# Attention stage: the instructions that stand between the waits and the work in the Pool scaling and Vector bias steps

A Trainium2 kernel in raw Bass, reviewed for correctness before it was run.

## The reference

~~~python
import numpy as np
import jax
import jax.numpy as jnp
def _softmax(x, axis=-1):
    return jax.nn.softmax(x, axis=axis)
def _gelu(x):
    return jax.nn.gelu(x, approximate=True)
def _silu(x):
    return jax.nn.silu(x)
def _sigmoid(x):
    return jax.nn.sigmoid(x)
def _layernorm(x, axis=-1, eps=1e-05):
    m = jnp.mean(x, axis=axis, keepdims=True)
    v = jnp.var(x, axis=axis, keepdims=True)
    return (x - m) / jnp.sqrt(v + eps)
def _scatter_add(tgt, idx, src, axis=0):
    return tgt.at[idx].add(src)
def _segment_sum(src, seg, n):
    return jax.ops.segment_sum(src, seg, n)
kernel_name = 'mk_cond_resid_d2_seqx_r2_30b40a'
def setup_inputs(seed: int=0):
    np.random.seed(seed)
    _w = jnp.asarray
    def _rec_inputs():
        import jax
        import jax.numpy as jnp
        _rk = jax.random.key(seed)
        x = -0.0002928 + 1 * jax.random.normal(jax.random.fold_in(_rk, 1), (8, 512, 512), jnp.float32)
        _lenS = 512 - jax.random.randint(jax.random.fold_in(_rk, 7), (8,), 0, max(1, 512 // 4) + 1, jnp.int32)
        _lenS2 = 512 - jax.random.randint(jax.random.fold_in(_rk, 8), (8,), 0, max(1, 512 // 4) + 1, jnp.int32)
        fside_16xSxS_0 = -5.72187e-05 + 0.999849 * jax.random.normal(jax.random.fold_in(_rk, 11), (16, 512, 512), jnp.float32)
        cond_64 = -0.0265395 + 0.99382 * jax.random.normal(jax.random.fold_in(_rk, 13), (8, 64), jnp.float32)
        _validS = jnp.arange(512)[None, :] < _lenS[:, None]
        _validS2 = jnp.arange(512)[None, :] < _lenS2[:, None]
        _causal = jnp.tril(jnp.ones((512, 512), dtype=bool))
        mask_BxS_bk0 = jnp.logical_not(jnp.broadcast_to(_validS[:, :], (8, 512)))
        return (x, fside_16xSxS_0, cond_64, mask_BxS_bk0)
    x, fside_16xSxS_0, cond_64, mask_BxS_bk0 = _rec_inputs()
    def _L0_cond_setup():
        import jax, jax.numpy as jnp
        import numpy as np
        B, N, DIM, H, DH = (2, 1024, 512, 16, 64)
        INNER = H * DH
        EPS = 1e-05
        def layernorm(x, g):
            mean = jnp.mean(x, axis=-1, keepdims=True)
            var = jnp.var(x, axis=-1, keepdims=True)
            return (x - mean) * jax.lax.rsqrt(var + EPS) * g
        key = jax.random.key(seed)
        ks = jax.random.split(key, 10)
        x = jax.random.normal(ks[0], (B, N, DIM), dtype=jnp.float32)
        attn_bias = jax.random.normal(ks[1], (H, N, N), dtype=jnp.float32)
        mask = jax.random.randint(ks[2], (B, N), 0, 2).astype(bool)
        g_in = jnp.ones((DIM,), dtype=jnp.float32)
        null_attn_bias = jax.random.normal(ks[3], (H,), dtype=jnp.float32)
        null_kv = jax.random.normal(ks[4], (2, DH), dtype=jnp.float32)
        Wq = jax.random.normal(ks[5], (DIM, INNER), dtype=jnp.float32) * 0.02
        Wkv = jax.random.normal(ks[6], (DIM, 2 * DH), dtype=jnp.float32) * 0.02
        Wo = jax.random.normal(ks[7], (INNER, DIM), dtype=jnp.float32) * 0.02
        g_out = jnp.ones((DIM,), dtype=jnp.float32)
        return {'x': x, 'attn_bias': attn_bias, 'mask': mask, 'g_in': g_in, 'null_attn_bias': null_attn_bias, 'null_kv': null_kv, 'Wq': Wq, 'Wkv': Wkv, 'Wo': Wo, 'g_out': g_out}
    _L0_cond_all = _L0_cond_setup()
    _L0_cond_in = {k: v for k, v in _L0_cond_all.items() if k in ('g_in', 'null_attn_bias', 'Wq', 'Wkv', 'Wo', 'g_out')}
    del _L0_cond_all
    def _L1_cond_setup():
        import jax, jax.numpy as jnp
        import numpy as np
        B, S, H = (4, 1024, 512)
        E = 8
        M = 256
        K = 2
        N_SHARED = 2
        SM = M * N_SHARED
        G = 64
        GE_TEMP = 1.0
        ALPHA = 0.001
        SEQ_AUX = True
        NORM_TOPK = True
        COS_TEMP = 0.78
        CONS_ALPHA = 0.01
        LEAKY_SLOPE = 0.01
        EPS_COS = 1e-08
        def _leaky(x):
            return jnp.where(x >= 0, x, LEAKY_SLOPE * x)
        def _moe_forward(hidden_states, g, wt, wg, w_gate, w_up, w_down, sw_gate, sw_up, sw_down):
            b, s, h = hidden_states.shape
            x = hidden_states.reshape(-1, h)
            T = x.shape[0]
            logits_h = x @ wt.T
            logits_g = g @ wg.T
            logits_g = jnp.repeat(logits_g, s, axis=0)
            logits = (logits_h + logits_g / GE_TEMP) / (1.0 + 1.0 / GE_TEMP)
            scores = jax.nn.softmax(logits, axis=-1)
            topk_w, topk_idx = jax.lax.top_k(scores, K)
            if K > 1 and NORM_TOPK:
                topk_w = topk_w / (topk_w.sum(-1, keepdims=True) + 1e-20)
            onehot = jax.nn.one_hot(topk_idx.reshape(b, s * K), E, dtype=jnp.float32)
            ce = onehot.sum(1) / (s * K / E)
            aux_loss = (ce * scores.reshape(b, s, E).mean(1)).sum(1).mean() * ALPHA
            gp = _leaky(jnp.einsum('th,ehm->etm', x, w_gate))
            up = jnp.einsum('th,ehm->etm', x, w_up)
            y_all = jnp.einsum('etm,emh->eth', gp * up, w_down)
            y_sel = y_all[topk_idx, jnp.arange(T)[:, None], :]
            y = (y_sel * topk_w[..., None]).sum(1).reshape(b, s, h)
            p = _leaky(hidden_states @ sw_gate) * (hidden_states @ sw_up) @ sw_down
            y = y + p
            num = jnp.sum(y * p, -1)
            den = jnp.maximum(jnp.linalg.norm(y, axis=-1), EPS_COS) * jnp.maximum(jnp.linalg.norm(p, axis=-1), EPS_COS)
            closs = CONS_ALPHA * jnp.mean(num / den / (1.0 + COS_TEMP))
            return (y, aux_loss + closs)
        key = jax.random.key(seed)
        ks = jax.random.split(key, 12)
        sh = 1.0 / np.sqrt(H)
        sm = 1.0 / np.sqrt(M)
        ssm = 1.0 / np.sqrt(SM)
        sg = 1.0 / np.sqrt(G)
        return {'hidden_states': jax.random.normal(ks[0], (B, S, H), jnp.float32), 'g': jax.random.normal(ks[1], (B, G), jnp.float32), 'wt': jax.random.uniform(ks[2], (E, H), jnp.float32, -sh, sh), 'wg': jax.random.uniform(ks[3], (E, G), jnp.float32, -sg, sg), 'w_gate': jax.random.uniform(ks[4], (E, H, M), jnp.float32, -sh, sh), 'w_up': jax.random.uniform(ks[5], (E, H, M), jnp.float32, -sh, sh), 'w_down': jax.random.uniform(ks[6], (E, M, H), jnp.float32, -sm, sm), 'sw_gate': jax.random.uniform(ks[7], (H, SM), jnp.float32, -sh, sh), 'sw_up': jax.random.uniform(ks[8], (H, SM), jnp.float32, -sh, sh), 'sw_down': jax.random.uniform(ks[9], (SM, H), jnp.float32, -ssm, ssm)}
    _L1_cond_all = _L1_cond_setup()
    _L1_cond_in = {k: v for k, v in _L1_cond_all.items() if k in ('wt', 'wg', 'w_gate', 'w_up', 'w_down', 'sw_gate', 'sw_up', 'sw_down')}
    del _L1_cond_all
    return {'x': x, 'fside_16xSxS_0': fside_16xSxS_0, 'cond_64': cond_64, 'mask_BxS_bk0': mask_BxS_bk0, 'L0_cond_g_in': _L0_cond_in['g_in'], 'L0_cond_null_attn_bias': _L0_cond_in['null_attn_bias'], 'L0_cond_Wq': _L0_cond_in['Wq'], 'L0_cond_Wkv': _L0_cond_in['Wkv'], 'L0_cond_Wo': _L0_cond_in['Wo'], 'L0_cond_g_out': _L0_cond_in['g_out'], 'L1_cond_wt': _L1_cond_in['wt'], 'L1_cond_wg': _L1_cond_in['wg'], 'L1_cond_w_gate': _L1_cond_in['w_gate'], 'L1_cond_w_up': _L1_cond_in['w_up'], 'L1_cond_w_down': _L1_cond_in['w_down'], 'L1_cond_sw_gate': _L1_cond_in['sw_gate'], 'L1_cond_sw_up': _L1_cond_in['sw_up'], 'L1_cond_sw_down': _L1_cond_in['sw_down']}
def reference(x, fside_16xSxS_0, cond_64, mask_BxS_bk0, L0_cond_g_in, L0_cond_null_attn_bias, L0_cond_Wq, L0_cond_Wkv, L0_cond_Wo, L0_cond_g_out, L1_cond_wt, L1_cond_wg, L1_cond_w_gate, L1_cond_w_up, L1_cond_w_down, L1_cond_sw_gate, L1_cond_sw_up, L1_cond_sw_down):
    import jax
    import jax.numpy as jnp
    def _L0_cond_ref(x, attn_bias, mask, g_in, null_attn_bias, null_kv, Wq, Wkv, Wo, g_out):
        import jax, jax.numpy as jnp
        import numpy as np
        B, N, DIM, H, DH = (2, 1024, 512, 16, 64)
        INNER = H * DH
        EPS = 1e-05
        def layernorm(x, g):
            mean = jnp.mean(x, axis=-1, keepdims=True)
            var = jnp.var(x, axis=-1, keepdims=True)
            return (x - mean) * jax.lax.rsqrt(var + EPS) * g
        b, n, _ = x.shape
        scale = DH ** (-0.5)
        xn = layernorm(x, g_in)
        q = (xn @ Wq).reshape(b, n, H, DH).transpose(0, 2, 1, 3) * scale
        kv = xn @ Wkv
        k, v = (kv[..., :DH], kv[..., DH:])
        nk = jnp.broadcast_to(null_kv[0], (b, 1, DH))
        nv = jnp.broadcast_to(null_kv[1], (b, 1, DH))
        k = jnp.concatenate([nk, k], axis=1)
        v = jnp.concatenate([nv, v], axis=1)
        sim = jnp.einsum('bhid,bjd->bhij', q, k)
        null_col = jnp.broadcast_to(null_attn_bias[:, None, None], (H, n, 1))
        bias = jnp.concatenate([null_col, attn_bias], axis=-1)
        sim = sim + bias
        neg = -jnp.finfo(sim.dtype).max
        j = n + 1
        causal_mask = jnp.triu(jnp.ones((n, j), dtype=bool), k=j - n + 1)
        sim = jnp.where(causal_mask, neg, sim)
        mask_p = jnp.pad(mask, ((0, 0), (1, 0)), constant_values=True)
        sim = jnp.where(mask_p[:, None, None, :], sim, neg)
        attn = jax.nn.softmax(sim, axis=-1)
        out = jnp.einsum('bhij,bjd->bhid', attn, v)
        out = out.transpose(0, 2, 1, 3).reshape(b, n, INNER)
        out = out @ Wo
        return layernorm(out, g_out)
    def _L1_cond_ref(hidden_states, g, wt, wg, w_gate, w_up, w_down, sw_gate, sw_up, sw_down):
        import jax, jax.numpy as jnp
        import numpy as np
        B, S, H = (4, 1024, 512)
        E = 8
        M = 256
        K = 2
        N_SHARED = 2
        SM = M * N_SHARED
        G = 64
        GE_TEMP = 1.0
        ALPHA = 0.001
        SEQ_AUX = True
        NORM_TOPK = True
        COS_TEMP = 0.78
        CONS_ALPHA = 0.01
        LEAKY_SLOPE = 0.01
        EPS_COS = 1e-08
        def _leaky(x):
            return jnp.where(x >= 0, x, LEAKY_SLOPE * x)
        def _moe_forward(hidden_states, g, wt, wg, w_gate, w_up, w_down, sw_gate, sw_up, sw_down):
            b, s, h = hidden_states.shape
            x = hidden_states.reshape(-1, h)
            T = x.shape[0]
            logits_h = x @ wt.T
            logits_g = g @ wg.T
            logits_g = jnp.repeat(logits_g, s, axis=0)
            logits = (logits_h + logits_g / GE_TEMP) / (1.0 + 1.0 / GE_TEMP)
            scores = jax.nn.softmax(logits, axis=-1)
            topk_w, topk_idx = jax.lax.top_k(scores, K)
            if K > 1 and NORM_TOPK:
                topk_w = topk_w / (topk_w.sum(-1, keepdims=True) + 1e-20)
            onehot = jax.nn.one_hot(topk_idx.reshape(b, s * K), E, dtype=jnp.float32)
            ce = onehot.sum(1) / (s * K / E)
            aux_loss = (ce * scores.reshape(b, s, E).mean(1)).sum(1).mean() * ALPHA
            gp = _leaky(jnp.einsum('th,ehm->etm', x, w_gate))
            up = jnp.einsum('th,ehm->etm', x, w_up)
            y_all = jnp.einsum('etm,emh->eth', gp * up, w_down)
            y_sel = y_all[topk_idx, jnp.arange(T)[:, None], :]
            y = (y_sel * topk_w[..., None]).sum(1).reshape(b, s, h)
            p = _leaky(hidden_states @ sw_gate) * (hidden_states @ sw_up) @ sw_down
            y = y + p
            num = jnp.sum(y * p, -1)
            den = jnp.maximum(jnp.linalg.norm(y, axis=-1), EPS_COS) * jnp.maximum(jnp.linalg.norm(p, axis=-1), EPS_COS)
            closs = CONS_ALPHA * jnp.mean(num / den / (1.0 + COS_TEMP))
            return (y, aux_loss + closs)
        y, _ = _moe_forward(hidden_states, g, wt, wg, w_gate, w_up, w_down, sw_gate, sw_up, sw_down)
        return y
    x = x + _L0_cond_ref(x, fside_16xSxS_0, mask_BxS_bk0, L0_cond_g_in, L0_cond_null_attn_bias, cond_64, L0_cond_Wq, L0_cond_Wkv, L0_cond_Wo, L0_cond_g_out)
    x = x + _L1_cond_ref(x, cond_64, L1_cond_wt, L1_cond_wg, L1_cond_w_gate, L1_cond_w_up, L1_cond_w_down, L1_cond_sw_gate, L1_cond_sw_up, L1_cond_sw_down)
    return x
_drawn_inputs = setup_inputs
def setup_inputs(seed=0):
    import zlib
    import numpy as np
    out = dict(_drawn_inputs(seed))
    spreads = {'L0_cond_g_in': (1.0, 0.2), 'L0_cond_g_out': (1.0, 0.2)}
    factors = {}
    for name, (base, spread) in spreads.items():
        noise = np.random.default_rng([zlib.crc32(name.encode()), seed]).standard_normal(out[name].shape)
        drawn = base * np.exp(spread * noise) if base else spread * noise
        out[name] = jnp.asarray(drawn.astype(out[name].dtype))
    for name, factor in factors.items():
        out[name] = (out[name] * factor).astype(out[name].dtype)
    return out
~~~

## The kernel before

This version passed the check below.

Parts that the change does not touch are left out, as marked.

~~~python
import concourse.bass as bass
from concourse import mybir
from contextlib import ExitStack
F32 = mybir.dt.float32
F32R = mybir.dt.float32r
I32 = mybir.dt.int32
U8 = mybir.dt.uint8
U32 = mybir.dt.uint32
ALU = mybir.AluOpType
ACT = mybir.ActivationFunctionType
AX = mybir.AxisListType
P = 128
B, S, D = 8, 512, 512
H, DH = 16, 64
INNER = H * DH
TB = S // P
T = B * TB
DC = D // P
IC = INNER // P
E, M, TOPK = 8, 256, 2
SM = 2 * M
SC = SM // P
MC = M // P
G = 64
SLOT_TILES = T * TOPK + E
EPS = 1e-5
TINY = 1e-20
LEAK = 0.01
MASKED = 2.0 ** 120
BANK = 512
HALF = H // 2
AHEAD = 2
CK = [AHEAD + P * (i + 1) for i in range(TB)]
BIAS_AT = [H * sum(CK[:i]) for i in range(TB)]
PLACES = 3
EW = DC * 2 * M + MC * D
EARLY_B = 2
def build(nc, x, fside, cond, mask, g_in, null_bias, Wq, Wkv, Wo, g_out,
          wt, wg, w_gate, w_up, w_down, sw_gate, sw_up, sw_down, out):
    dram = {
        "q_hi": nc.dram_tensor("q_hi_d", (B, INNER, S), F32, kind="Internal").ap(),
        "q_lo": nc.dram_tensor("q_lo_d", (B, INNER, S), F32, kind="Internal").ap(),
        "k_hi": nc.dram_tensor("k_hi_d", (B, DH, S), F32, kind="Internal").ap(),
        "k_lo": nc.dram_tensor("k_lo_d", (B, DH, S), F32, kind="Internal").ap(),
        "mask": nc.dram_tensor("mask_d", (1, B * S), F32, kind="Internal").ap(),
        "oT": nc.dram_tensor("oT_d", (T, P, INNER), F32, kind="Internal").ap(),
        "x1": nc.dram_tensor("x1_d", (B * S, D), F32, kind="Internal").ap(),
        "w_hi": nc.dram_tensor("w_hi_d", (E, P, EW), F32, kind="Internal").ap(),
        "w_lo": nc.dram_tensor("w_lo_d", (E, P, EW), F32, kind="Internal").ap(),
        "ys": nc.dram_tensor("ys_d", (SLOT_TILES * P, D), F32, kind="Internal").ap(),
    }
    with ExitStack() as ctx:
        psum = ctx.enter_context(nc.psum_tensor("psum", [P, 8 * BANK], F32))
        ident = ctx.enter_context(nc.sbuf_tensor("ident", [P, P], F32))
        pow_half = ctx.enter_context(nc.sbuf_tensor("pow_half", [P, TB], F32))
        eps = ctx.enter_context(nc.sbuf_tensor("eps", [P, TB], F32))
        spare = {eng: ctx.enter_context(nc.sbuf_tensor(f"spare_{eng}", [1, TB], F32)) for eng in ("dve", "pool")}
        constants_set = ctx.enter_context(nc.semaphore("constants_set"))
        stage_constants(nc, ident, pow_half, eps, constants_set)
        logits = ctx.enter_context(nc.sbuf_tensor("logits", [P, T, E], F32))
        route = {
            "weights": ctx.enter_context(nc.sbuf_tensor("top_weights", [P, TOPK, T], F32)),
            "slots": ctx.enter_context(nc.sbuf_tensor("slots", [P, TOPK, T], I32)),
            "tokens": ctx.enter_context(nc.sbuf_tensor("slot_tokens", [P, SLOT_TILES], I32)),
            "experts": ctx.enter_context(nc.sbuf_tensor("tile_experts", [1, SLOT_TILES], I32)),
            "ends": ctx.enter_context(nc.sbuf_tensor("expert_ends", [1, E], I32)),
        }
        wo_x1 = ctx.enter_context(nc.sbuf_tensor("wo_x1", [P, IC * D], F32))
        wo_stage = wo_x1[:].rearrange("p (c n) -> p c n", c=IC)
        x1 = [wo_x1[:, i * TB * D:(i + 1) * TB * D].rearrange("p (t d) -> p t d", t=TB) for i in range(2)]
        x1_loaded = [ctx.enter_context(nc.semaphore(f"x1_loaded{i}")) for i in range(2)]
        wo_loaded = ctx.enter_context(nc.semaphore("wo_loaded"))
        with ExitStack() as attention:
            resident = attention.enter_context(nc.sbuf_tensor("resident", [P, BIAS_AT[-1] + H * CK[-1]], F32))
            values = attention.enter_context(nc.sbuf_tensor("values", [P, B, TB, DH], F32))
            null_value = attention.enter_context(nc.sbuf_tensor("null_value", [P, DH], F32))
            stage_project(nc, x, fside, cond, mask, g_in, null_bias, Wq, Wkv, dram, psum, resident, wo_x1, ident,
                          pow_half, eps, spare, values, null_value)
            stage_attend(nc, cond, w_gate, w_up, w_down, dram, psum, resident, ident, spare, values, Wo, wo_stage,
                         wo_loaded)
        shared = {half: [ctx.enter_context(nc.sbuf_tensor(f"shared_{half}{n}", [P, DC, SM], F32R)) for n in range(3)]
                  for half in ("hi", "lo")}
        stage_output(nc, x, cond, wo_stage, wo_loaded, g_out, wt, wg, sw_gate, sw_up, sw_down, shared, dram, psum,
                     ident, pow_half, eps, spare, logits, x1, x1_loaded)
        partial = ctx.enter_context(nc.sbuf_tensor("partial", [P, EARLY_B * TB, D], F32))
        with ExitStack() as held:
            experts = held.enter_context(nc.sbuf_tensor("expert_weights", [P, PLACES * 2 * EW], F32R))
            experts_loaded = [held.enter_context(nc.semaphore(f"experts_loaded{i}")) for i in range(PLACES)]
            stage_route(nc, dram, psum, ident, logits, shared, route, experts, experts_loaded, x1, x1_loaded, partial)
            stage_experts(nc, dram, psum, ident, spare, experts, experts_loaded, route, x1, x1_loaded)
        stage_shared(nc, dram, psum, ident, spare, shared, route, x1, x1_loaded, partial, out)
def load_x1(eng, dram, x1, b, k, x1_loaded):
    eng.dma_start(x1[k][:], dram["x1"][bass.ds(b * S, S), :].rearrange("(t p) d -> p t d", p=P)
# ... lines 94 to 101 left out
def bias_of(resident, i, h):
    at = BIAS_AT[i] + h * CK[i]
    return resident[:, at:at + CK[i]]
def stage_constants(nc, ident, pow_half, eps, constants_set):
    with nc.Block() as block:
        @block.gpsimd
        def _(pool):
            pool.memset(ident[:], 0.0).then_inc(constants_set, 1)
            pool.memset(pow_half[:], -0.5).then_inc(constants_set, 1)
            pool.memset(eps[:], EPS).then_inc(constants_set, 1)
            pool.wait_ge(constants_set, 3)
            pool.affine_select(out=ident[:], in_=ident[:], compare_op=ALU.not_equal, fill=1.0, base=0,
                               pattern=[[-1, P]], channel_multiplier=1).then_inc(constants_set, 1)
def stage_project(nc, x, fside, cond, mask, g_in, null_bias, Wq, Wkv, dram, psum, resident, wo_x1, ident, pow_half,
                  eps, spare, values, null_value):
    with ExitStack() as ctx:
        def sb(name, shape, dt=F32):
            return ctx.enter_context(nc.sbuf_tensor(name, shape, dt))
        def sem(name):
            return ctx.enter_context(nc.semaphore(name))
# ... lines 122 to 153 left out
        NP = IC + 1
# ... lines 155 to 157 left out
        SMALL = 16 * 4
        EARLY, LATE = 1, 4
        AT_FIRST = (3, 5)
# ... lines 161 to 201 left out
        def _(pool):
# ... lines 203 to 212 left out
            def negate_biases(i):
# ... lines 214 to 216 left out
                pool.tensor_scalar(out=tile[:, :, AHEAD:CK[i]], in0=tile[:, :, AHEAD:CK[i]], scalar1=-1.0, scalar2=1.0,
                                   op0=ALU.mult, op1=ALU.mult).then_inc(bias_ready, 1)
                pool.tensor_scalar(out=tile[:, :, 0], in0=null_bias_sb[:], scalar1=-1.0, scalar2=1.0,
                                   op0=ALU.mult, op1=ALU.mult).then_inc(bias_ready, 1)
                pool.memset(tile[:, :, 1], MASKED).then_inc(bias_ready, 1)
                pool.wait_ge(bias_ready, 4 * i + 3)
# ... lines 223 to 233 left out
        def _(dve):
# ... lines 235 to 237 left out
            def measure(b):
# ... lines 239 to 241 left out
                for t in range(TB):
                    dve.wait_ge(ln_stats, TB * b + t + 1)
                    dve.memset(spare["dve"][:, t:t + 1], 0.0)
                    dve.bn_aggr(moments[:, t, :], stats[:, t, :]).then_inc(ln_moments, 1)
            def shift_and_scale(b):
                dve.wait_ge(ln_moments, TB * b + TB)
                dve.wait_ge(ln_rstd, b + 1)
                for t in range(TB):
                    dve.tensor_scalar(out=xin[:, t, :], in0=xin[:, t, :], scalar1=moments[:, t, 0:1],
                                      scalar2=rstd[:, t:t + 1], op0=ALU.subtract, op1=ALU.mult).then_inc(xn_ready, 1)
            def split_low(b, k, chunks):
                for c in chunks:
                    dve.wait_ge(xT_hi_ready, DC * b + c + 1)
                    dve.scalar_tensor_tensor(out=xT_lo[k][:, c, :], in0=x_bank[c % 2], scalar=g_col[:, c:c + 1],
                                             in1=xT_hi[k][:, c, :].bitcast(F32), op0=ALU.mult, op1=ALU.subtract
                                             ).then_inc(xT_lo_ready, 1)
            def lower_q(b, ns):
                for n in ns:
                    dve.wait_ge(q_hi_ready, IC * b + n + 1)
                    dve.scalar_tensor_tensor(out=q_lo[:, n % 2, :], in0=proj_bank[n % 4], scalar=-float(DH) ** -0.5,
                                             in1=q_hi[:, n % 2, :].bitcast(F32), op0=ALU.mult, op1=ALU.subtract
                                             ).then_inc(q_lo_ready, 1)
            def lower_k(b):
# ... lines 265 to 296 left out
            dve.wait_ge(loaded, SMALL)
            dve.tensor_scalar(out=mask_out[:], in0=mask_in, scalar1=-MASKED, scalar2=MASKED, op0=ALU.mult,
                              op1=ALU.add).then_inc(mask_ready, 1)
            split_low(0, 0, range(DC))
# ... lines 301 to 376 left out
        def _(pe):
            def transpose_x(b, chunks):
                pe.wait_ge(xn_ready, TB * b + TB)
                for c in chunks:
                    if not (isinstance(b, int) and b == 0 and c < 2):
                        pe.wait_ge(xT_lo_ready, DC * b + c - 1)
                    for t in range(TB):
                        last = pe.transpose(x_bank[c % 2][:, t * P:(t + 1) * P], xin[:, t, c * P:(c + 1) * P], ident[:])
                    last.then_inc(xT_full, 1)
            def transpose_v(b):
                pe.wait_ge(kv_copied, 2 * b + 2)
                pe.wait_ge(v_copied, b)
                for t in range(TB):
                    last = pe.transpose(v_bank[:, t * P:(t + 1) * P], kv_out[:, t * P:(t + 1) * P], ident[:])
                last.then_inc(vT_full, 1)
            def project(b, k):
# ... lines 393 to 412 left out
                        hi, lo = wq_hi[:, :, n * P:(n + 1) * P], wq_lo[:, :, n * P:(n + 1) * P]
                    else:
                        hi, lo = wkv_hi[:], wkv_lo[:]
                    out = proj_bank[n % 4]
                    for c in range(DC):
                        pe.matmul(out, hi[:, c, :], xT_hi[k][:, c, :], start=(c == 0), stop=False)
                        pe.matmul(out, hi[:, c, :], xT_lo[k][:, c, :], start=False, stop=False)
                        last = pe.matmul(out, lo[:, c, :], xT_hi[k][:, c, :], start=False, stop=(c == DC - 1))
                    last.then_inc(proj_full, 1)
            transpose_x(0, range(DC))
            for b in range(3):
                project(b, b % 2)
            with pe.Fori(1, (B - 2) // 2) as g:
                for i in range(2):
                    project(2 * g + 1 + i, 1 - i)
            project(B - 1, 1)
            transpose_v(B - 1)
def stage_attend(nc, cond, w_gate, w_up, w_down, dram, psum, resident, ident, spare, values, Wo, wo_stage,
                 wo_loaded):
    ORDER = (3, 0, 2, 1)
    RING, LEAD, QUAD = 16, 10, 4
    with ExitStack() as ctx:
        def sb(name, shape, dt=F32):
            return ctx.enter_context(nc.sbuf_tensor(name, shape, dt))
        def sem(name):
            return ctx.enter_context(nc.semaphore(name))
        queries = [sb(f"queries{i}", [P, 2, S], F32R) for i in range(2)]
        queries1 = [sb(f"queries_and_ones{i}", [P, 2, S], F32R) for i in range(2)]
        keys = sb("keys", [P, 2, AHEAD + S], F32R)
        keys1 = sb("keys_lo_and_mask", [P, 2, AHEAD + S], F32R)
        scores = [sb(f"scores{i}", [P, AHEAD + S]) for i in range(4)]
        null_key = sb("null_key", [P, 1])
        lowest = sb("lowest", [P, 4])
        probs = [sb(f"probs{i}", [P, AHEAD + S]) for i in range(RING)]
        probsT = [sb(f"probsT{i}", [P, 10 * P]) for i in range(2)]
        sums, rsums = sb("sums", [P, RING]), sb("rsums", [P, RING])
        v_now = sb("v_now", [P, TB * DH])
        null_col = sb("null_col", [P, 1])
        o_out = [sb(f"o_out{i}", [P, S]) for i in range(2)]
        w_in = [sb(f"w_in{i}", [P, D]) for i in range(2)]
        w_hi, w_lo = [sb(f"w_hi{i}", [P, D], F32R) for i in range(2)], [sb(f"w_lo{i}", [P, D], F32R) for i in range(2)]
        w_loaded, w_stored = [sem(f"w_loaded{i}") for i in range(2)], [sem(f"w_stored{i}") for i in range(2)]
        w_hi_ready, w_lo_ready = sem("w_hi_ready"), sem("w_lo_ready")
        queries_loaded = [sem(f"queries_loaded{i}") for i in range(2)]
        keys_loaded = sem("keys_loaded")
        null_loaded, null_split = sem("null_loaded"), sem("null_split")
        ones_set, keys_cleared = sem("ones_set"), sem("keys_cleared")
        scores_full, scores_biased = sem("scores_full"), sem("scores_biased")
        probs_ready, probsT_full = sem("probs_ready"), sem("probsT_full")
        probsT_even, probsT_odd = sem("probsT_even"), sem("probsT_odd")
        rsums_ready, probs_scaled = sem("rsums_ready"), sem("probs_scaled")
        bias_begun, scaling_begun = sem("bias_begun"), sem("scaling_begun")
        v_ready, bursts_weighed, o_ready = sem("v_ready"), sem("bursts_weighed"), sem("o_ready")
        o_stored = [sem(f"o_stored{i}") for i in range(2)]
        CUT = AHEAD + 2 * P
        UB = TB * H
        NH = H // 2
        UH = 2 * TB
        QB = UB // QUAD
        GB = 2 * NH
        WC = DC + MC
        LOADS = [(2, 2, 1)[k // 2] * 16 for k in range(WC)]
        PASSES = [(queries, keys[:].rearrange("p b n -> p (b n)")), (queries1, keys1[:].rearrange("p b n -> p (b n)"))]
        def tile_of(n):
            return ORDER[n % UH // 2]
        def head_of(n):
            return n // UH * 2 + n % 2
        banks_of, holder, before, at = [], [None] * 4, [], 0
        for n in range(4 * UH):
            taken = [at, at + 1] if tile_of(n) == TB - 1 else [at]
            held = [holder[k] for k in taken if holder[k] is not None]
            before.append(n - max(held) if held else None)
            for k in taken:
                holder[k] = n
            banks_of.append(at)
            at = (at + len(taken)) % 4
        PERIOD = 2 * UH
        def score_psum(n):
            start = BANK * banks_of[n % PERIOD] + (BANK - CUT if tile_of(n) == TB - 1 else 0)
            return psum[:, start:start + CK[tile_of(n)]]
        def units_since(n):
            return before[n % PERIOD + PERIOD]
        GROUPS = [(0, 1, 0), (1, 1, 4 * P), (2, 2, 8 * P), (4, 1, 0), (5, 1, 3 * P), (6, 2, 6 * P)]
        NG = len(GROUPS)
        HG = NG // 2 * NH
        def group_of(n):
            return n // UH * NG + [g for g, (u, units, _) in enumerate(GROUPS) if u <= n % UH < u + units][0]
        def group_ends(n):
# ... lines 501 to 507 left out
        def copy_group(n):
            u, units, at = GROUPS[group_of(n) % NG]
            width = units * (tile_of(n) + 1) * P
            return probsT[n % UH // QUAD][:, at:at + width], probsT_bank[group_of(n) % 2][:, 0:width]
        block = ctx.enter_context(nc.Block())
        @block.sync
# ... lines 514 to 561 left out
                        store_o(b, hp - 1)
                    elif not first:
                        store_o(b - 1, NH - 1)
            for part in (slice(0, DH), slice(DH, P)):
                for row, dst in ((0, null_key), (1, null_col)):
                    sp.dma_start(dst[part, :], cond[row:row + 1, :].rearrange("a d -> d a"),
                                 allow_slow_non_contiguous=True).then_inc(null_loaded, 16)
            sp.wait_ge(keys_cleared, 3)
            load_keys(0)
            load_queries(0, 0)
            load_queries(0, 1)
            load_weights(0, 0)
            load_weights(0, 1)
            sp.dma_start(wo_stage, Wo.rearrange("(c p) n -> p c n", p=P)).then_inc(wo_loaded, 16)
            body(0, first=True)
            with sp.Fori(1, B - 1) as b:
                body(b)
            body(B - 1, last=True)
            store_o(B - 1, NH - 1)
            for k in range(2):
                sp.wait_ge(o_stored[k], 16 * B * NH // 2)
                sp.wait_ge(w_stored[k], 16 * B * WC)
        @block.gpsimd
        def _(pool):
            def split_weights(e, k):
                pool.wait_ge(w_loaded[k % 2], sum(LOADS[k % 2::2]) * e + sum(LOADS[k % 2:k + 1:2]))
                pool.wait_ge(w_stored[k % 2], 16 * WC * e + 32 * (k // 2))
                pool.tensor_tensor(out=spare["pool"][:, k % 2:k % 2 + 1], in0=ident[0:1, 0:1], in1=ident[0:1, 0:1],
                                   op=ALU.mult)
                pool.tensor_copy(w_hi[k % 2][:], w_in[k % 2][:]).then_inc(w_hi_ready, 1)
                pool.wait_ge(w_hi_ready, WC * e + k + 1)
                pool.tensor_tensor(out=w_lo[k % 2][:], in0=w_in[k % 2][:], in1=w_hi[k % 2][:].bitcast(F32),
                                   op=ALU.subtract).then_inc(w_lo_ready, 1)
            def scale(b, n):
                if n % QUAD == 0:
                    pool.wait_ge(rsums_ready, QB * b + n // QUAD + 1)
                    pool.sem_inc(scaling_begun, 1)
                row = probs[n % RING][:, AHEAD:CK[tile_of(n)]]
                pool.tensor_scalar(out=row, in0=row, scalar1=rsums[:, n % RING:n % RING + 1], scalar2=1.0,
                                   op0=ALU.mult, op1=ALU.mult).then_inc(probs_scaled, 1)
            def body(b):
                for n in range(UB):
                    scale(b, n)
                    if n == QUAD:
                        if not (isinstance(b, int) and b == 0):
                            pool.wait_ge(bursts_weighed, GB * b)
                        pool.tensor_copy(v_now[:], values[:, bass.ds(b, 1), :, :].rearrange("p a t d -> p (a t d)")
                                         ).then_inc(v_ready, 1)
                    if n % UH == 6 and n // UH < WC:
                        split_weights(b, n // UH)
            body(0)
            with pool.Fori(1, B) as b:
                body(b)
        @block.vector
        def _(dve):
            def add_bias(b, n):
                i, h = tile_of(n), head_of(n)
                dve.wait_ge(scores_full, UB * b + n + 1)
                if not (isinstance(b, int) and b == 0 and n < 4):
                    dve.wait_ge(probs_ready, UB * b + n - 3)
                dve.sem_inc(bias_begun, 1)
                dve.tensor_tensor_reduce(out=scores[n % 4][:, 0:CK[i]], in0=score_psum(n), in1=bias_of(resident, i, h),
                                         scale=1.0, scalar=3.0e38, op0=ALU.add, op1=ALU.min,
                                         accum_out=lowest[:, n % 4:n % 4 + 1]).then_inc(scores_biased, 1)
            def invert_sums(b, m):
                dve.wait_ge(probs_ready, UB * b + QUAD * (m + 1))
                at = QUAD * m % RING
                dve.reciprocal(rsums[:, at:at + QUAD], sums[:, at:at + QUAD]).then_inc(rsums_ready, 1)
            def copy_probs(b, n):
                dve.wait_ge(probsT_full, UB * b + n + 1)
                if not (isinstance(b, int) and b == 0 and n < 2 * QUAD):
                    dve.wait_ge(bursts_weighed, GB * b + n // QUAD - 1)
                dst, src = copy_group(n)
                dve.tensor_copy(dst, src).then_inc(probsT_odd, 1)
            def add_null(b, hp):
                dve.wait_ge(bursts_weighed, GB * b + 2 * hp + 2)
                if not (isinstance(b, int) and b == 0 and hp < 2):
                    dve.wait_ge(o_stored[hp % 2], 16 * (NH // 2 * b + hp // 2))
                dve.tensor_scalar(out=o_out[hp % 2][:], in0=o_bank[hp % 2],
                                  scalar1=null_col[:], scalar2=None, op0=ALU.add).then_inc(o_ready, 1)
            def body(b, first=False, last=False):
                for n in range(UB):
                    if n + LEAD - 1 < UB:
                        add_bias(b, n + LEAD - 1)
                    elif not last:
                        add_bias(b + 1, n + LEAD - 1 - UB)
                    if n % QUAD == 0:
                        m = n // QUAD + 1
                        if m < QB:
                            invert_sums(b, m)
                        elif not last:
                            invert_sums(b + 1, m - QB)
                    if group_ends(n) and group_of(n) % 2:
                        copy_probs(b, n)
                    if n % UH == 3:
                        if n > UH:
                            add_null(b, n // UH - 1)
# ... lines 659 to 680 left out
        def _(act):
# ... lines 682 to 689 left out
            def copy_probs(b, n):
                act.wait_ge(probsT_full, UB * b + n + 1)
                if not (isinstance(b, int) and b == 0 and n < 2 * QUAD):
                    act.wait_ge(bursts_weighed, GB * b + n // QUAD - 1)
                dst, src = copy_group(n)
                act.activation(dst, src, ACT.Copy).then_inc(probsT_even, 1)
# ... lines 696 to 710 left out
        def _(pe):
# ... lines 712 to 726 left out
            def transpose_probs(b, n):
# ... lines 728 to 732 left out
                for j in range(i + 1):
                    last = pe.transpose(probsT_bank[g % 2][:, at + j * P:at + (j + 1) * P],
                                        probs[n % RING][:, AHEAD + j * P:AHEAD + (j + 1) * P], ident[:])
                last.then_inc(probsT_full, 1)
            def weigh_values(b, g):
# ... lines 738 to 742 left out
                if half == 0 and not (isinstance(b, int) and b == 0 and hp < 2):
                    pe.wait_ge(o_ready, NH * b + hp - 1)
                for n in range(QUAD * half, QUAD * (half + 1), 2):
                    i = tile_of(n)
                    cols = slice(i * P, (i + 1) * P)
# ... lines 748 to 753 left out
            def body(b, first=False, last=False):
                for n in range(UB):
# ... lines 756 to 758 left out
                    elif not last:
                        score(b + 1, n + LEAD - UB)
                    if n % QUAD == 1:
                        g = n // QUAD - 1
                        if g >= 0:
                            weigh_values(b, g)
# ... lines 765 to 775 left out
def stage_output(nc, x, cond, wo_stage, wo_loaded, g_out, wt, wg, sw_gate, sw_up, sw_down, shared, dram, psum, ident,
                 pow_half, eps, spare, logits, x1_in, x1_loaded):
    with ExitStack() as ctx:
        def sb(name, shape, dt=F32):
            return ctx.enter_context(nc.sbuf_tensor(name, shape, dt))
        def sem(name):
            return ctx.enter_context(nc.semaphore(name))
# ... lines 783 to 809 left out
        WO_PARTS = [(0, 4), (4, IC)]
        WO_STARTS = [lo for lo, hi in WO_PARTS]
        SPLIT_AT = {0: 0, 1: 1, T - 2: 2}
# ... lines 813 to 869 left out
        def _(pool):
# ... lines 871 to 878 left out
            def step(t, k, m):
# ... lines 880 to 885 left out
                pool.wait_ge(y_ready, t + 1)
                pool.tensor_tensor(out=x1[k][:], in0=x1[k][:], in1=g_rows[:], op=ALU.mult).then_inc(y_scaled, 1)
                pool.wait_ge(y_scaled, t + 1)
                pool.wait_ge(x_loaded[k], 16 * m + 16)
# ... lines 890 to 892 left out
        def _(dve):
# ... lines 894 to 899 left out
            def step(t, k, m):
# ... lines 901 to 904 left out
                dve.wait_ge(ln_stats, t + 1)
                dve.memset(spare["dve"][:, 0:1], 0.0)
                dve.bn_aggr(moments[:, k, :], stats[:]).then_inc(ln_moments, 1)
                dve.wait_ge(ln_moments, t + 1)
# ... lines 909 to 912 left out
                dve.tensor_scalar(out=x1[k][:], in0=out_bank[k], scalar1=moments[:, k, 0:1], scalar2=rstd[:, k:k + 1],
                                  op0=ALU.subtract, op1=ALU.mult).then_inc(y_ready, 1)
                if known(t) and t in SPLIT_AT:
                    n = SPLIT_AT[t]
# ... lines 917 to 961 left out
        def _(pe):
# ... lines 963 to 979 left out
            def transpose_x1(t, k):
                pe.wait_ge(x1_ready, t + 1)
                pe.wait_ge(x1T_copied, t)
                for c in range(DC):
                    last = pe.transpose(x1T_bank[:, c * P:(c + 1) * P], x1[k][:, c * P:(c + 1) * P], ident[:])
                last.then_inc(x1T_full, 1)
            def route(t):
# ... lines 987 to 1003 left out
def stage_route(nc, dram, psum, ident, logits, shared, route, experts, experts_loaded, x1, x1_loaded, partial):
    with ExitStack() as ctx:
        def sb(name, shape, dt=F32):
            return ctx.enter_context(nc.sbuf_tensor(name, shape, dt))
        def sem(name):
            return ctx.enter_context(nc.semaphore(name))
        NTE = [P, T, E]
        PAIRS = TOPK * T
        HOT = 8
        GROUPS = PAIRS // HOT
# ... lines 1014 to 1061 left out
        def _(pool):
# ... lines 1063 to 1075 left out
            for g in range(GROUPS):
# ... lines 1077 to 1079 left out
                pool.tensor_tensor(out=tile_hot[g % 2][:], in0=in_tile[g % 2][:],
                                   in1=token_no[:, HOT * g:HOT * (g + 1)].unsqueeze(2).to_broadcast([P, HOT, SLOT_TILES]),
                                   op=ALU.mult).then_inc(tile_hot_ready, 1)
        @block.scalar
        def _(act):
# ... lines 1085 to 1106 left out
        def _(dve):
# ... lines 1108 to 1116 left out
            def pick(hot, values, n):
                then(dve.tensor_reduce(out=best[:, n, :], in_=values[:], axis=AX.X, op=ALU.max))
                then(dve.tensor_tensor(out=work[:], in0=values[:], in1=over_experts(best[:, n, :]), op=ALU.is_equal))
                then(dve.scalar_tensor_tensor(out=work[:], in0=work[:], scalar=-float(E), in1=over_tiles(expert_no[:]),
                                              op0=ALU.mult, op1=ALU.add))
                then(dve.tensor_reduce(out=low[:], in_=work[:], axis=AX.X, op=ALU.min))
                then(dve.tensor_tensor(out=hot[:], in0=work[:], in1=over_experts(low[:]), op=ALU.is_equal))
            def choose_first():
                dve.wait_ge(iotas, 1)
                pick(first, logits, 0)
                then(dve.scalar_tensor_tensor(out=taken[:], in0=first[:], scalar=-MASKED, in1=logits[:], op0=ALU.mult,
                                              op1=ALU.add))
            def choose_second():
# ... lines 1130 to 1161 left out
            def own_tiles(end):
# ... lines 1163 to 1169 left out
                for n in range(PLACES, E, PLACES):
                    then(dve.tensor_scalar(out=owner_past[:], in0=tile_expert[:], scalar1=float(n), scalar2=-float(PLACES),
                                           op0=ALU.is_ge, op1=ALU.mult))
                    then(dve.tensor_tensor(out=owner[0:1, :], in0=owner[0:1, :], in1=owner_past[:], op=ALU.add))
                then(dve.tensor_scalar(out=owner[0:1, :], in0=owner[0:1, :], scalar1=float(2 * EW * E), scalar2=None,
                                       op0=ALU.mult))
                then(dve.tensor_tensor(out=route["experts"][:], in0=owner[0:1, :], in1=tile_expert[:], op=ALU.add))
            def place_pairs(src, end):
                then(dve.tensor_tensor(out=tiles[:], in0=ends[end][:], in1=tiles[:], op=ALU.subtract))
                then(dve.tensor_scalar(out=tiles[:], in0=tiles[:], scalar1=float(P), scalar2=None, op0=ALU.mult))
                then(dve.tensor_tensor(out=work[:], in0=runs[src][:], in1=totals[:], op=ALU.subtract))
                then(dve.tensor_tensor(out=work[:], in0=work[:], in1=over_tiles(tiles[:]), op=ALU.add))
                then(dve.tensor_tensor(out=work[:], in0=grid(pre_bank), in1=work[:], op=ALU.add))
                for n, hot in enumerate((first, second)):
                    then(dve.tensor_tensor(out=taken[:], in0=hot[:], in1=work[:], op=ALU.mult))
                    then(dve.tensor_reduce(out=slot_f[:, n, :], in_=taken[:], axis=AX.X, op=ALU.add))
                then(dve.tensor_copy(route["slots"][:], slot_f[:]))
# ... lines 1187 to 1194 left out
            def weigh_pairs():
                dve.wait_ge(exps_ready, 2)
                then(dve.tensor_reduce(out=exp_sum[:], in_=exps[:], axis=AX.X, op=ALU.add))
                then(dve.reciprocal(score[:, 0, :], exp_sum[:]))
                then(dve.tensor_tensor(out=score[:, 1, :], in0=score[:, 1, :], in1=score[:, 0, :], op=ALU.mult))
                then(dve.tensor_tensor(out=norm[:], in0=score[:, 0, :], in1=score[:, 1, :], op=ALU.add))
                then(dve.tensor_scalar(out=norm[:], in0=norm[:], scalar1=TINY, scalar2=None, op0=ALU.add))
                then(dve.reciprocal(exp_sum[:], norm[:]))
                then(dve.tensor_tensor(out=route["weights"][:], in0=score[:],
                                       in1=exp_sum[:].unsqueeze(1).to_broadcast([P, TOPK, T]), op=ALU.mult))
            def one_hot(g):
                if g >= 2:
# ... lines 1207 to 1219 left out
            def hide(b, j):
# ... lines 1221 to 1224 left out
                dve.wait_ge(leaky_ready, n)
                dve.tensor_tensor(out=hidden[j % 2][:], in0=up_bank[j % 2], in1=leak[j % 2][:], op=ALU.mult
                                  ).then_inc(hidden_ready, 1)
                dve.wait_ge(h_hi_ready, n)
# ... lines 1229 to 1273 left out
        def _(pe):
            def transpose_x(b, c):
# ... lines 1276 to 1278 left out
                for t in range(TB):
                    done = pe.transpose(x_bank(b, c)[:, t * P:(t + 1) * P], x1[b][:, t, c * P:(c + 1) * P], ident[:])
                done.then_inc(xT_full, 1)
            def three(out, hi, lo, rhs_hi, rhs_lo, start, stop):
# ... lines 1283 to 1340 left out
def stage_experts(nc, dram, psum, ident, spare, experts, experts_loaded, route, x1, x1_loaded):
    with ExitStack() as ctx:
        def sb(name, shape, dt=F32):
            return ctx.enter_context(nc.sbuf_tensor(name, shape, dt))
        def sem(name):
            return ctx.enter_context(nc.semaphore(name))
# ... lines 1347 to 1365 left out
        N = SLOT_TILES
# ... lines 1367 to 1384 left out
        def _(pool):
            def step(s, k, m):
# ... lines 1387 to 1389 left out
                pool.wait_ge(rows_ready, s + 1)
                pool.tensor_tensor(out=spare["pool"][:, 0:1], in0=ident[0:1, 0:1], in1=ident[0:1, 0:1], op=ALU.mult)
                pool.indirect_dma_start(out=xg[k][:], out_offset=None, in_=dram["x1"],
                                        in_offset=bass.IndirectOffsetOnAxis(ap=rows[k][:].bitcast(U32), axis=0)
# ... lines 1394 to 1396 left out
        def _(sp):
            def make_ready(e):
                sp.wait_ge(experts_loaded[e % PLACES], 32 * (e // PLACES + 1))
                sp.sem_inc(experts_ready, 1)
            for e in range(1, PLACES):
                load_expert(sp, dram, experts, e, experts_loaded)
# ... lines 1403 to 1451 left out
        def _(dve):
# ... lines 1453 to 1462 left out
            def step(s, k, m):
# ... lines 1464 to 1471 left out
                if from_third(s):
                    dve.wait_ge(hT_full, s - 1)
                dve.tensor_tensor(out=hidden[k][:], in0=up_bank[k][:, M:2 * M], in1=leak[k][:], op=ALU.mult
                                  ).then_inc(hidden_ready, 1)
            lower_xT(0, 0)
# ... lines 1477 to 1479 left out
        def _(pe):
# ... lines 1481 to 1484 left out
            def transpose_x(s, k, m):
# ... lines 1486 to 1488 left out
                for c in range(DC):
                    last = pe.transpose(xT_bank[k][:, c * P:(c + 1) * P], xg[k][:, c * P:(c + 1) * P], ident[:])
                last.then_inc(xT_full, 1)
            def three(out, hi, lo, at, start, stop):
# ... lines 1493 to 1499 left out
            def transpose_h(s, k):
# ... lines 1501 to 1503 left out
                for c in range(MC):
                    last = pe.transpose(hT_bank[k][:, c * P:(c + 1) * P], hidden[k][:, c * P:(c + 1) * P], ident[:])
                last.then_inc(hT_full, 1)
            def down(s, k):
# ... lines 1508 to 1532 left out
def stage_shared(nc, dram, psum, ident, spare, shared, route, x1, x1_loaded, partial, out):
    with ExitStack() as ctx:
        def sb(name, shape, dt=F32):
            return ctx.enter_context(nc.sbuf_tensor(name, shape, dt))
        def sem(name):
            return ctx.enter_context(nc.semaphore(name))
# ... lines 1539 to 1558 left out
        LAST = B - EARLY_B - 1
# ... lines 1560 to 1631 left out
        def _(dve):
# ... lines 1633 to 1637 left out
            def add_picked(acc, n, q, h):
                dve.wait_ge(picked_loaded[n], 16 * TOPK * (h + 1))
                for j, added in enumerate((first_added, total_ready)):
                    dve.scalar_tensor_tensor(out=acc, in0=picked[n][j],
                                             scalar=route["weights"][:, j, bass.ds(q, 1)], in1=acc,
                                             op0=ALU.mult, op1=ALU.add).then_inc(added, 1)
                    if j == 0:
                        dve.wait_ge(first_added, q + 1)
# ... lines 1646 to 1721 left out
_INS = ['x', 'fside_16xSxS_0', 'cond_64', 'mask_BxS_bk0', 'L0_cond_g_in', 'L0_cond_null_attn_bias', 'L0_cond_Wq',
        'L0_cond_Wkv', 'L0_cond_Wo', 'L0_cond_g_out', 'L1_cond_wt', 'L1_cond_wg', 'L1_cond_w_gate', 'L1_cond_w_up',
        'L1_cond_w_down', 'L1_cond_sw_gate', 'L1_cond_sw_up', 'L1_cond_sw_down']
def kernel(**inputs):
# ... lines 1726 to 1730 left out
    for name in _INS:
        a = np.ascontiguousarray(inputs[name])
        arrays[f"in_{name}"] = a
        args.append(nc.dram_tensor(f"in_{name}", a.shape, mybir.dt.from_np(a.dtype), kind="ExternalInput").ap())
    out = nc.dram_tensor("out", (B, S, D), F32, kind="ExternalOutput").ap()
# ... lines 1736 to 1739 left out
~~~

## The change

The attention stage placed a sequencer semaphore increment after the waits of `scale` on GpSimd and of `add_bias` on VectorE. The change replaces each increment with a one-element engine instruction that carries the wait: a `tensor_tensor` into a small new tile `waited`, and a `memset` into `spare["dve"]`. This follows the pattern already used in `measure`, `split_weights` and the expert gather. The semaphores `bias_begun` and `scaling_begun` are removed, and the scratch columns rotate from one use to the next.

~~~diff
--- before.py
+++ after.py
@@ -445,8 +445,9 @@
         lowest = sb("lowest", [P, 4])
         probs = [sb(f"probs{i}", [P, AHEAD + S]) for i in range(RING)]
         probsT = [sb(f"probsT{i}", [P, 10 * P]) for i in range(2)]
         sums, rsums = sb("sums", [P, RING]), sb("rsums", [P, RING])
+        waited = sb("waited", [1, 4])
         v_now = sb("v_now", [P, TB * DH])
         null_col = sb("null_col", [P, 1])
         o_out = [sb(f"o_out{i}", [P, S]) for i in range(2)]
         w_in = [sb(f"w_in{i}", [P, D]) for i in range(2)]
@@ -460,9 +461,8 @@
         scores_full, scores_biased = sem("scores_full"), sem("scores_biased")
         probs_ready, probsT_full = sem("probs_ready"), sem("probsT_full")
         probsT_even, probsT_odd = sem("probsT_even"), sem("probsT_odd")
         rsums_ready, probs_scaled = sem("rsums_ready"), sem("probs_scaled")
-        bias_begun, scaling_begun = sem("bias_begun"), sem("scaling_begun")
         v_ready, bursts_weighed, o_ready = sem("v_ready"), sem("bursts_weighed"), sem("o_ready")
         o_stored = [sem(f"o_stored{i}") for i in range(2)]
         CUT = AHEAD + 2 * P
         UB = TB * H
@@ -594,9 +594,10 @@
                                    op=ALU.subtract).then_inc(w_lo_ready, 1)
             def scale(b, n):
                 if n % QUAD == 0:
                     pool.wait_ge(rsums_ready, QB * b + n // QUAD + 1)
-                    pool.sem_inc(scaling_begun, 1)
+                    pool.tensor_tensor(out=waited[:, n // QUAD % 4:n // QUAD % 4 + 1], in0=ident[0:1, 0:1], in1=ident[0:1, 0:1],
+                                       op=ALU.mult)
                 row = probs[n % RING][:, AHEAD:CK[tile_of(n)]]
                 pool.tensor_scalar(out=row, in0=row, scalar1=rsums[:, n % RING:n % RING + 1], scalar2=1.0,
                                    op0=ALU.mult, op1=ALU.mult).then_inc(probs_scaled, 1)
             def body(b):
@@ -618,9 +619,9 @@
                 i, h = tile_of(n), head_of(n)
                 dve.wait_ge(scores_full, UB * b + n + 1)
                 if not (isinstance(b, int) and b == 0 and n < 4):
                     dve.wait_ge(probs_ready, UB * b + n - 3)
-                dve.sem_inc(bias_begun, 1)
+                dve.memset(spare["dve"][:, n % 2:n % 2 + 1], 0.0)
                 dve.tensor_tensor_reduce(out=scores[n % 4][:, 0:CK[i]], in0=score_psum(n), in1=bias_of(resident, i, h),
                                          scale=1.0, scalar=3.0e38, op0=ALU.add, op1=ALU.min,
                                          accum_out=lowest[:, n % 4:n % 4 + 1]).then_inc(scores_biased, 1)
             def invert_sums(b, m):
~~~

## The check

The check is the build for the chip, then a run in the instruction-level simulator with its race detector on. The run must end, and the outputs must be finite and agree with the reference within bounds. The ways it can end:

A. it passes
B. a data race: two accesses to the same memory (SBUF, PSUM or DRAM) that nothing orders, a PSUM bank conflict among them
C. a semaphore race: a wait that different increments can meet, or an increment or clear that is not ordered with a wait and can change what the wait sees
D. deadlock or hang: instructions wait on each other for ever, whether the build finds the cycle, the simulator stops, or the run times out
E. NaN or inf turns up in an output or on the way
F. wrong values: finite, but they differ from the reference by more than the check allows
G. a read of memory that was never written or still holds another tile's data, or an access out of bounds
H. the build refuses the kernel: no space, an operand or instruction that the hardware rules do not allow, or a check of the builder such as low-precision accumulation
I. the chip stops the program with an error

## The review, before the run

**Semaphores.** `bias_begun` and `scaling_begun` are only incremented in the lines shown, and no wait on either is shown. Removing them changes no other count. The waits on `rsums_ready`, `scores_full` and `probs_ready` are untouched, as are the increments of `scores_biased` and `probs_scaled`. No new cycle of waits appears.

**Waits still cover the real work.** A dummy engine instruction between a wait and its consumer is the pattern of `measure` (`wait_ge(ln_stats…)`, `memset`, `bn_aggr`), which passed. The bias add and the first scale cannot start before their dummy.

**Space, shapes and values.** `waited` is `[1, 4]` F32, so 16 bytes per partition on top of about 203,500 of the roughly 208 KiB usable. `spare["dve"]` is `[1, TB]`, so columns 0 and 1 exist. `ident` was set long before. Neither scratch tile is read, so no value and no uninitialised read depends on them. All indices are Python integers, inside `Fori` too.

**`waited` on Pool.** Column `n // QUAD % 4` is reused after four groups.
- Group m waits for `rsums_ready` of m, which waits for `probs_ready` up to unit 4m+3.
- That unit reuses the `probs` slot of unit 4(m-4)+3, because `RING` is 16. The slot is free only after its transpose, which follows the scaling of group m-4.
- That scaling comes after the dummy of group m-4 in Pool's queue, so the old write is complete before the new one starts.
- The tile is separate from `spare["pool"]`, so `split_weights` cannot collide with it.

This is safe, and four columns are enough.

**`spare["dve"]` on VectorE.** `dve.memset(spare["dve"][:, n % 2:n % 2 + 1], 0.0)` reuses a column after two units. The memset carries no increment. Its completion is known only through a later VectorE instruction, first of all `scores_biased` of the same unit. What the memset of unit n has waited for is this:
- `probs_ready, UB * b + n - 3` proves that the reduce of unit n-4 finished. It is skipped for the first four units.
- `scores_full` proves what PE waited for before it reused the banks.

Tile 3 takes two banks and the others one, in order (3, 0, 2, 1). Units 0 and 1 take banks 0,1 and 2,3; units 2 to 7 take 0, 1, 2, 3, 0, 1. `units_since` is therefore 3, 2, 2, 3, 3, 4, 4, 4 over eight units.

Unit 2 waits for unit 0, so its memset is ordered. Unit 3 takes bank 1, also held by unit 0. The memset of unit 3 therefore knows that unit 0 is done, but nothing about unit 1, whose memset wrote the same column. In steady state unit 5 of a group knows unit 1 and needs unit 3. Only n % 8 equal to 1 or 2 is proved.

The other VectorE waits do not help. `invert_sums` in iteration n waits for units up to n+7 when unit n+9 has already been issued. `copy_probs` and `add_null` wait for older work.

With four columns both chains would reach far enough, as they do for `scores[n % 4]` and `lowest[:, n % 4]`. With two, only program order on VectorE separates the two writes.

**Does program order suffice?** The Trainium skill, "VectorE: DVE Perf Modes", says the pipeline drain is not a data-visibility fence, though its measured cases are reads after writes. The existing code points the same way. `measure` uses a column per `t`, where no wait separates the memsets. `stage_output` uses one column, where `ln_moments` is awaited each step. `stage_route` chains its VectorE instructions through `then(...)`. A detector that follows semaphores would report a write-write race on this scratch, although no result depends on it. If it trusts VectorE order for writes, the kernel passes.

**Least trusted place:** the two-column rotation in `add_bias`.

Chances: A 0.30, B 0.62, C 0.01, D 0.02, E 0.005, F 0.01, G 0.01, H 0.02, I 0.005.

Forecast: B

## The result

The version failed with a data race.

~~~text
RaceCondition: Single-core race (core 0)
WRITE(spare_dve) without proper synchronization with prior op WRITE(spare_dve) which is DVE instruction #255, but this WRITE is only synchronized with DVE instructions through #254.
Prior Instruction I-2893 : DVE Memset wait:S[scores_full]>=2 out=[dt.float32@spare_dve_set+1:[[4, 1], [1, 1]]] mode=Const constant=0 
Current Instruction I-2899 : DVE Memset wait:S[scores_full]>=4 out=[dt.float32@spare_dve_set+1:[[4, 1], [1, 1]]] mode=Const constant=0 
~~~

## The repair

A later version passed the same check. Against the failing version:

~~~diff
--- before.py
+++ after.py
@@ -614,19 +614,19 @@
             with pool.Fori(1, B) as b:
                 body(b)
         @block.vector
         def _(dve):
             def add_bias(b, n):
                 i, h = tile_of(n), head_of(n)
                 dve.wait_ge(scores_full, UB * b + n + 1)
                 if not (isinstance(b, int) and b == 0 and n < 4):
                     dve.wait_ge(probs_ready, UB * b + n - 3)
-                dve.memset(spare["dve"][:, n % 2:n % 2 + 1], 0.0)
+                dve.memset(spare["dve"][:, n % 4:n % 4 + 1], 0.0)
                 dve.tensor_tensor_reduce(out=scores[n % 4][:, 0:CK[i]], in0=score_psum(n), in1=bias_of(resident, i, h),
                                          scale=1.0, scalar=3.0e38, op0=ALU.add, op1=ALU.min,
                                          accum_out=lowest[:, n % 4:n % 4 + 1]).then_inc(scores_biased, 1)
             def invert_sums(b, m):
                 dve.wait_ge(probs_ready, UB * b + QUAD * (m + 1))
                 at = QUAD * m % RING
                 dve.reciprocal(rsums[:, at:at + QUAD], sums[:, at:at + QUAD]).then_inc(rsums_ready, 1)
             def copy_probs(b, n):
                 dve.wait_ge(probsT_full, UB * b + n + 1)
~~~

## Why

**Fault.** Two lines of the failing version meet. `dve.memset(spare["dve"][:, n % 2:n % 2 + 1], 0.0)` writes one of two columns and carries no increment. For most units the waits above it in `add_bias` do not prove that the memset of unit n-2 has finished.

**Naming the two instructions.** `add_bias` waits for `scores_full, UB * b + n + 1`. With b = 0, the wait `>=2` belongs to unit 1 and `>=4` to unit 3. Both memsets write offset 1 of the tensor, which is `n % 2` = 1.

**What unit 3 knows.** For b = 0 and n < 4 the wait on `probs_ready` is skipped, so only `scores_full` is left.
- By the `banks_of` loop, unit 0 (tile 3) takes banks 0 and 1, and unit 1 (tile 3) takes banks 2 and 3.
- Unit 2 then takes bank 0, and unit 3 takes bank 1.
- Before PE writes unit 3 into bank 1, it has to know that VectorE has read unit 0. `scores_full>=4` therefore proves unit 0's `tensor_tensor_reduce`, which increments `scores_biased`.
- It proves nothing about unit 1.

The message fits. The prior memset is #255 and the synchronisation reaches #254. The reduce of unit 0 stands directly before the memset of unit 1 if the first `add_bias` calls are issued in a row.

Program order on VectorE is not counted as ordering between the two writes, and the message says as much. Unit 2 came earlier and drew no complaint: bank 0 was held by unit 0, whose memset wrote column 0, so that pair is ordered.

**Not only the start.** In steady state `units_since` over eight units is 3, 2, 2, 3, 3, 4, 4, 4, and the `probs_ready` wait reaches only unit n-4. A distance of two is covered only where the value is 2. The run stopped at the first case, so the later ones were not run.

**Repair.** `n % 4` is the whole change.
- Units 0 to 3 of the first trip now write four different columns.
- From then on unit n reuses the column of unit n-4. The wait `probs_ready, UB * b + n - 3` orders that pair: the probabilities of unit n-4 come from its scores, whose reduce follows its memset on VectorE.
- The existing reuse of `scores[n % 4]` and `lowest[:, n % 4]` rests on the same wait.
- `UB` is 64, a multiple of four, so the rotation carries over from one b to the next.
- `spare["dve"]` is `[1, TB]` with `TB` = 4, so column 3 exists.

This cures the race: semaphores now order every reuse of a column. Three columns would not be enough by the same arithmetic (not run). Unit 13 would reuse the column of unit 10 but takes bank 1, held by unit 9, and its `probs_ready` wait also reaches only unit 9.

**Nothing to do with it.** The repair leaves the `waited` tile, the Pool `tensor_tensor` and the removal of `bias_begun` and `scaling_begun` as they were, and the later version passed.

**Not settled.** The lines of PE's `score` and of the ScalarE step are left out, so their waits on `scores_biased` are inferred from `banks_of` and from the message. Whether the memset could simply be dropped was not run.

## On a chip

No harm follows from the code shown: both memsets come from VectorE, both write 0.0, and no shown line reads `spare["dve"]`, so either order leaves the same bytes. This rests on the code alone; the failing version was not run on a chip.

## The review in hindsight

The forecast B was right, and the place given least trust, "the two-column rotation in `add_bias`", is the one that failed. The deciding step was: "Unit 3 takes bank 1, also held by unit 0. The memset of unit 3 therefore knows that unit 0 is done, but nothing about unit 1, whose memset wrote the same column." The tool names this pair, with waits `>=2` and `>=4`.

The review also said that four columns would reach far enough, which the repair confirms, and that `waited` with four columns was safe, which the unchanged Pool lines confirm.

One question was left open: whether the checker trusts VectorE order for two writes. The review used the existing columns in `measure` and the `then(...)` chains as evidence that it does not, and the run agrees.

## What to carry to other kernels

When a semaphore instruction is replaced by a dummy engine write, the dummy's scratch becomes a buffer of its own and needs the same reuse count as any other, even if nobody reads it. Ask which earlier write to that column the waits before it prove finished. Program order on one engine did not count as ordering between two writes here. Size the rotation to the distance that the waits already prove, as `scores[n % 4]` did, and check the first trip separately, where some waits are skipped.
